# A change to a kernel

A Trainium2 kernel in raw Bass. Each change is traced through the code before it is run; then its result is given, and at the end why.

## The inputs

From the reference program:

~~~python
kernel_name = 'mk_perceiver_d1_seqx_r8_d3f6a2'
~~~

The reference program's inputs, by name, type and shape:

~~~text
x: float32 [1, 128, 512]
ctx_4096: float32 [1, 2048, 512]
mask_BxSxS2_ff0: float32 [1, 128, 2048]
L0_xattn_wq: float32 [512, 4096]
L0_xattn_wk: float32 [512, 1024]
L0_xattn_wv: float32 [512, 1024]
L0_xattn_wo: float32 [4096, 512]
L0_attn_in_proj_w: float32 [18560, 512]
L0_attn_conv_w: float32 [10240, 1, 4]
L0_attn_conv_b: float32 [10240]
L0_attn_dt_bias: float32 [128]
L0_attn_A_log: float32 [128]
L0_attn_D: float32 [128]
L0_attn_norm_weight: float32 [8192]
L0_attn_out_proj_w: float32 [512, 8192]
L0_ffn_weight_quantized: int32 [131072]
L0_ffn_weight_scales: float32 [512, 32]
L0_ffn_weight_zero_points: int32 [512, 32]
L0_ffn_bias: float32 [512]
~~~

## The kernel

This version passes the check below. Parts that the changes do not touch are left out, as marked.

~~~python
from contextlib import ExitStack
import numpy as np
import concourse.bass as bass
from concourse import mybir
F32 = mybir.dt.float32
F32R = mybir.dt.float32r
I32 = mybir.dt.int32
ALU = mybir.AluOpType
ACT = mybir.ActivationFunctionType
X_AXIS = mybir.AxisListType.X
P = 128
DM = 512
KC = DM // P
# ... lines 14 to 19 left out
INTER = 8192
CH = INTER // 512
# ... lines 22 to 26 left out
BCC = 4
XT_TILES = INTER // P + 4 * BCC
NG = 8
QG = 32
PAIRS = (slice(0, KC // 2), slice(KC // 2, KC))
HALVES = (slice(0, DM // 2), slice(DM // 2, DM))
# ... lines 33 to 36 left out
def at_least(eng, sem, count):
    if not isinstance(count, int) or count > 0:
        eng.wait_ge(sem, count)
def keep_wait_apart(eng):
    eng.nop(nofuse=True)
def build(nc, x, mask, ctx_t, rope_k_cos, rope_k_sin, rope_q_cos, rope_q_sin, wk, wv, wq, wo, w_dt, w_bc,
          w_hs, w_gate, w_out, conv_w, conv_b, dt_bias, a_log, d_skip, norm_w, q_packed, q_scale, q_zero,
          q_bias, out):
    with ExitStack() as whole:
        def sb(name, shape, dt=F32, scope=whole):
            return scope.enter_context(nc.sbuf_tensor(name, shape, dt))
        xres = sb("xres", [P, DM])
        for_q = ExitStack()
        qx_lo = sb("qx_lo", [P, KC, P], F32R, for_q)
        qx_hi = sb("qx_hi", [P, KC, P], F32R, for_q)
        for_q.close()
        xn = sb("xn", [P, DM])
        bias_bc = sb("bias_bc", [P, DM])
# ... lines 55 to 65 left out
        attn = ExitStack()
# ... lines 67 to 77 left out
        third = ExitStack()
# ... lines 79 to 82 left out
        third.close()
        diagonal = ExitStack()
        diag_hi = sb("diag_hi", [P, HG, P], F32R, diagonal)
        diagonal.close()
# ... lines 87 to 93 left out
        arriving = ExitStack()
        wk_raw = sb("wk_raw", [P, KC, DH], F32, arriving)
        wv_raw = sb("wv_raw", [P, KC, DH], F32, arriving)
        wqo_raw = sb("wqo_raw", [P, KC, 512], F32, arriving)
        arriving.close()
# ... lines 99 to 111 left out
        stage = ExitStack()
        ctx_raw = sb("ctx_raw", [P, KB, KC, 512], F32, stage)
        stage.close()
        output = ExitStack()
        sb("probs_of_three", [P, HG - 1, SK], F32, output)
        attn_hi = sb("attn_hi", [P, HG, P], F32R, output)
        attn_lo = sb("attn_lo", [P, HG, P], F32R, output)
        output.close()
        turned = ExitStack()
        probs_r = sb("probs_r", [P, HG, SK], F32R, turned)
        diag_lo = probs_r[:, :, 0:P]
        turned.close()
        probs = sb("probs", [P, HG, SK], F32, attn)
        attn.close()
        mam = ExitStack()
        arriving = ExitStack()
        w_gate_sb = sb("w_gate_sb", [P, 2, KC, 512], F32, arriving)
# ... lines 129 to 135 stand in the diff
        cb = sb("cb", [P, XT_TILES], F32, mam)
        nw = sb("nw", [P, INTER // P], F32, mam)
        d_bc = sb("d_bc", [P, MH], F32, mam)
        dtb_bc = sb("dtb_bc", [P, MH], F32, mam)
        alog_bc = sb("alog_bc", [P, MH], F32, mam)
        scale_sb = sb("scale_sb", [P, KC, QG], F32, mam)
        zero_sb = sb("zero_sb", [P, KC, QG], I32, mam)
        packed = sb("packed", [P, KC, DM // 2], I32, mam)
        after_decay = ExitStack()
        digits = sb("digits", [P, KC, DM // 2, 2], I32, after_decay)
        weights = sb("weights", [P, KC, DM], F32, after_decay)
        wT = sb("wT", [P, KC, DM], F32, after_decay)
        after_decay.close()
        decay = sb("decay", [P, MH, P], F32, mam)
        pre = ExitStack()
        bc_acc = sb("bc_acc", [P, 4 * BCC, P], F32, pre)
# ... lines 152 to 158 stand in the diff
        dt_x = sb("dt_x", [P, MH], F32, mam)
        dt_t = sb("dt_t", [P, 4, MH], F32, mam)
        dt = sb("dt", [P, MH], F32, mam)
        a_dt = sb("a_dt", [P, MH], F32, mam)
        x_dt = sb("x_dt", [P, 2, HC, PH], F32, mam)
        x_skip = sb("x_skip", [P, 2, 512], F32, mam)
        gate = sb("gate", [P, 2, 512], F32, mam)
        y = sb("y", [P, 2, 512], F32, mam)
        conv = sb("conv", [P, 2, 4, P], F32, mam)
        hsT = sb("hsT", [P, 2, 4, P], F32, mam)
        pre = ExitStack()
        steps_hi = sb("steps_hi", [P, HC, P], F32R, pre)
        steps_lo = sb("steps_lo", [P, HC, P], F32R, pre)
# ... lines 172 to 179 stand in the diff
        square_sum = sb("square_sum", [P, 2], F32, mam)
        ms = sb("ms", [P, 1], F32, mam)
        ms_eps = sb("ms_eps", [P, 1], F32, mam)
        group_scale = sb("group_scale", [P, 1], F32, mam)
        mam.close()
        bank = [whole.enter_context(nc.psum_tensor(f"bank{i}", [P, 512], F32)) for i in range(8)]
        ring_a = bank[0:4]
        ring_b = bank[4:6]
        pv_bank, oq_bank = bank[6], bank[7]
        dt_bank = bank[1]
        bc_bank = [bank[0], bank[2], bank[3], bank[4]]
        segsum_bank = [bank[5], bank[6], bank[7], bank[1]]
        def ygT_bank(t, last_chunk):
            return bank[3] if last_chunk and t >= 2 else bank[5]
        names = """consts_ready below_ready ones_r_ready below_r_ready x_in mask_in tables_in bias_in wk_in wv_in
            wq_in wo_in out_stored xres_half_added norm_stats norm_agg norm_eps norm_rstd xn_ready xnT_mm xnT_ready
            qx_hi_ready qx_lo_ready first_wq_hi first_wq_lo wq_hi_ready wq_lo_ready wo_hi_ready wo_lo_ready
            attn_hi_ready attn_lo_ready ctx_hi_ready ctx_lo_ready wk_hi_ready wk_lo_ready wv_hi_ready wv_lo_ready
            kproj_ready krope_mul krope_add k_hi_ready k_lo_ready qproj_ready qrope_mul qrope_add qT_mm qT_hi_ready
            qT_lo_ready vproj_ready v_copied vT_mm v_hi_ready v_lo_ready scores_ready scores_masked neg_max_ready
            probs_ready pT_mm pt_hi_ready pt_lo_ready pv_ready inv_sum_ready inv_hi_ready inv_lo_ready diag_ready
            bcast_mm bcast_ready attn_out_ready oproj_ready res_added small_in dequant_in dt_in gate_in0 gate_in1
            hs_in0 hs_in1 wout_in0 wout_in1 dt_mm dt_step dt_act neg_a a_dt_ready bc_mm bc_tap bc_tap_added bc_conv
# ... lines 203 to 209 stand in the diff
        first_ctx_in = [whole.enter_context(nc.semaphore(f"first_ctx_in{i}")) for i in range(2)]
        ctx_in = [whole.enter_context(nc.semaphore(f"ctx_in{b}")) for b in range(KB)]
        rope_k_in = [whole.enter_context(nc.semaphore(f"rope_k_in{b}")) for b in range(KB)]
        gate_in, hs_in, wout_in = ([s[f"{n}{i}"] for i in range(2)] for n in ("gate_in", "hs_in", "wout_in"))
        block = whole.enter_context(nc.Block())
        @block.sync
        def _(sp):
            sp.dma_start(xres[:, :], x).then_inc(s["x_in"], 16)
            sp.dma_start(wk_raw[:, :, :], wk[0]).then_inc(s["wk_in"], 16)
# ... lines 219 to 224 left out
            for i, two in enumerate(PAIRS):
# ... lines 226 to 258 left out
            for i in range(BCC):
                ring, sem = (w_gate_sb, gate_in) if i < 2 else (w_out_sb, wout_in)
# ... lines 261 to 263 left out
            for dst, src in ((dtb_bc, dt_bias), (alog_bc, a_log), (d_bc, d_skip)):
                sp.dma_start(dst[:, :], src.partition_broadcast(P)).then_inc(s["small_in"], 16)
            sp.dma_start(cw[:, :, :], conv_w).then_inc(s["small_in"], 16)
            sp.dma_start(cb[:, :], conv_b).then_inc(s["small_in"], 16)
            sp.dma_start(nw[:, :], norm_w).then_inc(s["small_in"], 16)
# ... lines 269 to 277 left out
            for i in range(2):
                sp.wait_ge(s["bc_mm"], i + 3)
                sp.dma_start(w_out_sb[:, i, :, :], w_out[i]).then_inc(wout_in[i], 16)
            def refill(n, i, hs, gate, out_w):
# ... lines 282 to 288 left out
                if out_w:
                    sp.wait_ge(s["out_mm"], c)
                    sp.dma_start(w_out_sb[:, 1 - i, :, :], w_out[c + 1]).then_inc(wout_in[1 - i], 16)
# ... lines 292 to 295 left out
            with sp.Fori(1, CH // 2 - 2) as n:
                refill(n, 0, True, True, True)
                refill(n, 1, True, True, True)
            refill(CH // 2 - 2, 0, True, True, True)
            refill(CH // 2 - 2, 1, False, True, True)
            refill(CH // 2 - 1, 0, False, False, True)
            for i, cols in enumerate(HALVES):
                sp.wait_ge(s["ffn_added"], i + 1)
                sp.dma_start(out[:, cols], xres[:, cols]).then_inc(s["out_stored"], 16)
            sp.wait_ge(s["out_stored"], 32)
        @block.tensor
        def _(pe):
            def pairs(dst, left_hi, left_lo, right_hi, right_lo, first, last):
                pe.matmul(dst, left_hi, right_hi, start=first, stop=False)
                pe.matmul(dst, left_hi, right_lo, start=False, stop=False)
                return pe.matmul(dst, left_lo, right_hi, start=False, stop=last)
# ... lines 312 to 316 left out
            def first_head(g):
                return isinstance(g, int) and g == 0
            def project_k_block(g, b):
# ... lines 320 to 323 left out
                for c in range(KC):
                    if first_head(g):
                        pe.wait_ge(s["ctx_lo_ready"], 2 * b + c // 2 + 1 if b < 2 else b + 3)
                    last = pairs(ring_a[b][:, :], wk_hi[:, c, :], wk_lo[:, c, :],
# ... lines 328 to 330 left out
            def project_q(g):
                if first_head(g):
                    pe.wait_ge(s["qx_lo_ready"], 1)
                for c in range(KC):
# ... lines 335 to 338 left out
                    last = pairs(oq_bank[:, :], qx_hi[:, c, :], qx_lo[:, c, :], wqo_hi[:, c, :], wqo_lo[:, c, :],
# ... lines 340 to 356 left out
            def project_v_block(g, b):
# ... lines 358 to 360 left out
                for c in range(KC):
                    last = pairs(ring_a[b][:, :], wv_hi[:, c, :], wv_lo[:, c, :],
# ... lines 363 to 378 left out
            def scores(g):
                pe.wait_ge(s["qT_lo_ready"], g + 1)
                for h in range(HG):
                    for b in range(KB):
# ... lines 383 to 388 left out
                        pairs(ring_a[b][:, :], qT_hi[:, h, :], qT_lo[:, h, :], k_hi[:, b * 512:(b + 1) * 512],
# ... lines 390 to 404 left out
            def attend(g, last_head):
                for t in range(KT + 2):
# ... lines 407 to 412 left out
                    if t == sum_steps(last_head)[2]:
                        if first_head(g) or not isinstance(g, int):
# ... lines 415 to 422 left out
                    if t >= 2:
                        j = t - 2
                        pe.wait_ge(s["pt_lo_ready"], KT * g + j + 1)
                        last = pairs(pv_bank[:, :], v_hi[:, j, :], v_lo[:, j, :], pt_hi[j % 3], pt_lo[j % 3],
                                     j == 0, j == KT - 1)
                last.then_inc(s["pv_ready"], 1)
            def project_out(g):
                pe.wait_ge(s["wo_lo_ready"], g + 1)
                pe.wait_ge(s["attn_lo_ready"], g + 1)
                for h in range(HG):
                    last = pairs(oq_bank[:, :], attn_hi[:, h, :], attn_lo[:, h, :], wqo_hi[:, h, :], wqo_lo[:, h, :],
# ... lines 434 to 462 left out
            for dst, cols in zip((oq_bank, bank[0]), HALVES):
                for h in range(HG):
                    pe.wait_ge(s["attn_lo_ready"], G + h // 2)
                    last = pairs(dst[:, 0:DM // 2], attn_hi[:, h, :], attn_lo[:, h, :], wqo_hi[:, h, cols],
                                 wqo_lo[:, h, cols], h == 0, h == HG - 1)
# ... lines 468 to 474 left out
            def project_transposed(dst, w, done):
                for t in range(4):
                    for c in range(KC):
                        last = pe.matmul(dst[:, t * P:(t + 1) * P], w[:, c, t * P:(t + 1) * P], xnT[:, c, :],
                                         start=c == 0, stop=c == KC - 1)
                last.then_inc(done, 1)
            for i in range(BCC):
                ring, sem = (w_gate_sb, gate_in) if i < 2 else (w_out_sb, wout_in)
                pe.wait_ge(sem[i % 2], 16)
                project_transposed(bc_bank[i], ring[:, i % 2, :, :], s["bc_mm"])
            def segment_sums(n):
                for j in range(2):
                    at_least(pe, s["decay_ready"], 4 * n + j - 3)
# ... lines 488 to 495 left out
                for j in range(2):
                    at_least(pe, s["decay_ready"], 4 * n + j - 1)
# ... lines 498 to 500 left out
                              start=True, stop=True).then_inc(s["odd_mm"], 1)
            pe.wait_ge(s["below_r_ready"], 1)
            segment_sums(0)
            with pe.Fori(1, CH // 2) as n:
                segment_sums(n)
            def hs_step(n, i):
                pe.wait_ge(hs_in[i], 16 * n + 16)
                if not (isinstance(n, int) and n == 0):
# ... lines 509 to 536 stand in the diff
                if not last_chunk and not (isinstance(n, int) and n == 0):
                    hs_step(n + i, 1 - i)
                pe.wait_ge(s["hs_act"], c + 1)
                at_least(pe, s["x_ready"], c)
                for t in range(4):
                    last = pe.transpose(bank[3][:, t * P:(t + 1) * P], hsT[:, i, t, :], ident[:, :])
                last.then_inc(s["hsT_mm"], 1)
                if first:
                    pe.wait_ge(s["xnT_lo_ready"], 1)
                    pe.wait_ge(s["first_gate_lo"], 2)
                else:
                    pe.wait_ge(s["gate_lo_ready"], c)
                at_least(pe, s["gate_act"], c)
                for k in range(KC):
                    last = pairs(bank[2][:, :], xnT_hi[:, k, :], xnT_lo[:, k, :], w_gate_hi[:, k, :],
# ... lines 552 to 554 left out
                pe.wait_ge(s["m_ready"], c + 1)
                at_least(pe, s["y_sum"], c)
                for h in range(HC):
                    last = pe.matmul(bank[4][:, h * PH:(h + 1) * PH], m_t[:, i, h, :], x_dt[:, i, h, :],
                                     start=True, stop=True)
                last.then_inc(s["y_mm"], 1)
                if not first:
                    out_step(n + i - 1, 1 - i)
                else:
# ... lines 564 to 570 stand in the diff
                last.then_inc(s["ygT_mm"], 1)
            pe.wait_ge(s["bc_tap"], 4)
            pe.wait_ge(s["bc_conv"], 4)
            hs_step(0, 0)
            pe.wait_ge(s["decay_ready"], 2 * CH)
            hs_step(0, 1)
            pe.wait_ge(s["bc_act_ready"], BCC)
            pe.wait_ge(s["decay_ready"], 2 * CH)
            for g in range(G):
                last = pe.matmul(bank[5 + g // 4][:, (g % 4) * P:(g % 4 + 1) * P], bc_act[:, g, :], bc_act[:, 8 + g, :],
                                 start=True, stop=True)
            last.then_inc(s["g_mm"], 1)
# ... lines 583 to 585 left out
            with pe.Fori(1, CH // 2 - 1) as n:
                chunk_step(n, 0, False, False)
                chunk_step(n, 1, False, False)
            chunk_step(CH // 2 - 1, 0, False, False)
            chunk_step(CH // 2 - 1, 1, False, True)
            out_step(CH // 2 - 1, 1)
            def transpose_weights(c):
                for o in range(KC):
                    last = pe.transpose(bank[1 + c][:, o * P:(o + 1) * P], weights[:, o, c * P:(c + 1) * P],
# ... lines 595 to 603 left out
            for dst, cols in zip((bank[5], bank[0]), HALVES):
                for c in range(KC):
                    pe.wait_ge(s["wT_ready"], c + 1)
                    last = pe.matmul(dst[:, 0:DM // 2], xnT[:, c, :], wT[:, c, cols], start=c == 0, stop=c == KC - 1)
                last.then_inc(s["ffn_mm"], 1)
        @block.scalar
        def _(act):
            def wq_high(g):
                act.wait_ge(s["wq_in"], 16 * (g + 1))
                act.activation(wqo_hi[:, :, :], wqo_raw[:, :, :], ACT.Copy).then_inc(s["wq_hi_ready"], 1)
            def wo_high(g):
                act.wait_ge(s["wo_in"], 16 * (g + 1))
                act.activation(wqo_hi[:, :, :], wqo_raw[:, :, :], ACT.Copy).then_inc(s["wo_hi_ready"], 1)
            def attn_high(g):
                act.wait_ge(s["attn_out_ready"], g + 1)
                act.activation(attn_hi[:, :, :].rearrange("p h t -> p (h t)"), probs[:, 1, 0:512], ACT.Copy)\
                    .then_inc(s["attn_hi_ready"], 1)
            def q_high(g):
                act.wait_ge(s["qT_mm"], g + 1)
                act.activation(qT_hi[:, :, :].rearrange("p h t -> p (h t)"), ring_b[0][:, :], ACT.Copy)\
                    .then_inc(s["qT_hi_ready"], 1)
            def k_high(g, b):
                act.wait_ge(s["krope_add"], KB * g + b + 1)
                act.activation(k_hi[:, b * 512:(b + 1) * 512], rope_a[:, (b + 1) % 2, :], ACT.Copy)\
# ... lines 628 to 635 left out
            def v_copy(g, b):
# ... lines 637 to 640 left out
                act.activation(rope_b[:, b % 2, :], ring_a[b][:, :], ACT.Copy).then_inc(s["v_copied"], 1)
            def v_high(g, b):
                act.wait_ge(s["vT_mm"], KB * g + b + 1)
                act.activation(v_hi[:, 4 * b:4 * b + 4, :].rearrange("p t d -> p (t d)"), ring_b[b % 2][:, :],
                               ACT.Copy).then_inc(s["v_hi_ready"], 1)
            def v_rest(g):
                for b in range(KB - 1):
                    v_high(g, b)
                    if b == 0 and not (isinstance(g, int) and g == 0):
# ... lines 650 to 664 left out
            def pt_high(g, last_head):
                for t in range(KT):
# ... lines 667 to 671 left out
                    act.activation(pt_hi[t % 3], ring_b[(t + 1) % 2][:, :], ACT.Copy).then_inc(s["pt_hi_ready"], 1)
                    if t == sum_steps(last_head)[3]:
                        act.wait_ge(s["bcast_mm"], g + 1)
                        act.activation(probs[:, 2, 0:512], oq_bank[:, :], ACT.Copy).then_inc(s["bcast_ready"], 1)
                if not last_head:
                    v_copy(g + 1, 1)
            def ctx_high(b, pieces=slice(0, KC)):
                act.activation(ctx_hi[:, pieces, b * 512:(b + 1) * 512], ctx_raw[:, b, pieces, :], ACT.Copy)\
                    .then_inc(s["ctx_hi_ready"], 1)
            act.wait_ge(first_ctx_in[0], 16)
            ctx_high(0, PAIRS[0])
            act.wait_ge(s["xnT_mm"], 1)
            act.activation(qx_hi[:, :, :].rearrange("p c t -> p (c t)"), oq_bank[:, :], ACT.Copy)\
                .then_inc(s["qx_hi_ready"], 1)
            act.wait_ge(first_ctx_in[1], 16)
            ctx_high(0, PAIRS[1])
            act.wait_ge(s["wq_in"], 16)
            for two, done in zip(PAIRS, (s["first_wq_hi"], s["wq_hi_ready"])):
                act.activation(wqo_hi[:, two, :], wqo_raw[:, two, :], ACT.Copy).then_inc(done, 1)
            act.wait_ge(ctx_in[1], 16)
            ctx_high(1, PAIRS[0])
            ctx_high(1, PAIRS[1])
# ... lines 694 to 717 left out
            for i in range(2):
                act.wait_ge(s["attn_out_ready"], G + i)
                act.activation(attn_hi[:, 2 * i:2 * i + 2, :].rearrange("p h t -> p (h t)"),
                               probs[:, 1, 256 * i:256 * (i + 1)], ACT.Copy).then_inc(s["attn_hi_ready"], 1)
            act.wait_ge(s["xnT_mm"], 2)
            act.activation(xnT[:, :, :].rearrange("p c t -> p (c t)"), oq_bank[:, :], ACT.Copy)\
                .then_inc(s["xnT_ready"], 1)
            act.wait_ge(s["xnT_ready"], 1)
            act.activation(xnT_hi[:, :, :], xnT[:, :, :], ACT.Copy).then_inc(s["xnT_hi_ready"], 1)
# ... lines 727 to 732 left out
            for i in range(BCC):
                act.wait_ge(s["bc_mm"], i + 1)
                for t in range(4):
                    tile = 4 * i + t
                    act.activation(bc_acc[:, tile, :], bc_bank[i][:, t * P:(t + 1) * P], ACT.Identity,
                                   bias=cb[:, INTER // P + tile:INTER // P + tile + 1],
                                   scale=cw[:, INTER // P + tile, 3:4]).then_inc(s["bc_tap"], 1)
            def decays(n):
                for i in range(2):
                    for j in range(2):
                        act.wait_ge(s["odd_mm" if i else "even_mm"], 2 * n + j + 1)
                        act.activation(
                            decay[:, bass.ds(16 * n + 8 * i + 4 * j, 4), :].rearrange("p h l -> p (h l)"),
                            segsum_bank[2 * i + j][:, :], ACT.Exp).then_inc(s["decay_ready"], 1)
            decays(0)
            with act.Fori(1, CH // 2) as n:
                decays(n)
            for i in range(BCC):
                act.wait_ge(s["bc_conv"], 4 * (i + 1))
                act.activation(bc_act[:, 4 * i:4 * i + 4, :].rearrange("p t l -> p (t l)"),
                               bc_acc[:, 4 * i:4 * i + 4, :].rearrange("p t l -> p (t l)"), ACT.Silu)\
                    .then_inc(s["bc_act_ready"], 1)
# ... lines 755 to 768 stand in the diff
                if not (isinstance(n, int) and n == 0):
                    act.wait_ge(s["hs_act"], c - 1)
                for t in range(4):
                    act.activation(conv[:, i, t, :], bank[i][:, t * P:(t + 1) * P], ACT.Identity,
                                   bias=cb[:, bass.ds(4 * c + t, 1)],
                                   scale=cw[:, bass.ds(4 * c + t, 1), 3:4].rearrange("p a b -> p (a b)"))\
                        .then_inc(s["hs_tap"], 1)
            def silu_step(n, i):
                c = 2 * n + i
                act.wait_ge(s["hs_conv"], 12 * (c + 1))
                if not (isinstance(n, int) and n == 0):
# ... lines 780 to 782 left out
            def chunk_act(n, i, last_chunk):
                c = 2 * n + i
                if not last_chunk:
                    tap_step(n + i, 1 - i)
                act.wait_ge(s["gate_mm"], c + 1)
                if not (isinstance(n, int) and n == 0):
                    act.wait_ge(s["y_gated"], c - 1)
                act.activation(gate[:, i, :], bank[2][:, :], ACT.Silu).then_inc(s["gate_act"], 1)
# ... lines 791 to 797 stand in the diff
                if not (isinstance(n, int) and n == 0 and i == 0):
                    act.wait_ge(s["square_ready"], c)
# ... lines 800 to 809 stand in the diff
            silu_step(0, 0)
            chunk_act(0, 0, False)
            chunk_act(0, 1, False)
            with act.Fori(1, CH // 2 - 1) as n:
                chunk_act(n, 0, False)
                chunk_act(n, 1, False)
            chunk_act(CH // 2 - 1, 0, False)
            chunk_act(CH // 2 - 1, 1, True)
            for c in range(KC):
                if c == 2:
                    act.wait_ge(s["xnT_mm"], 3)
                    act.activation(xnT[:, :, :].rearrange("p c t -> p (c t)"), oq_bank[:, :], ACT.Copy)\
                        .then_inc(s["xnT_ready"], 1)
                act.wait_ge(s["wT_mm"], c + 1)
                act.activation(wT[:, c, :], bank[1 + c][:, :], ACT.Copy).then_inc(s["wT_ready"], 1)
        @block.vector
        def _(dve):
# ... lines 827 to 830 left out
            def layer_norm(n):
# ... lines 832 to 834 left out
                dve.tensor_scalar(xn[:, :], xres[:, :], mean_var[:, 0:1], rstd[:, 0:1], ALU.subtract, ALU.mult)\
                    .then_inc(s["xn_ready"], 1)
            def k_rotate(g, b):
                blk, slot = slice(b * 512, (b + 1) * 512), (b + 1) % 2
                dve.wait_ge(s["kproj_ready"], KB * g + b + 1)
                if b == 0 and not (isinstance(g, int) and g == 0):
# ... lines 841 to 846 left out
                dve.tensor_tensor(rope_a[:, slot, :], ring_a[b][:, :], cos_k[:, blk], ALU.mult)
                dve.tensor_tensor(rope_b[0:64, slot, :], ring_a[b][64:128, :], sin_k[64:128, blk], ALU.mult)
                dve.tensor_tensor(rope_b[64:128, slot, :], ring_a[b][0:64, :], sin_k[0:64, blk], ALU.mult)\
# ... lines 850 to 853 left out
            def q_rotate(g):
# ... lines 855 to 859 left out
                dve.tensor_tensor(rope_a[:, 0, :].rearrange("p (h d) -> p h d", d=DH // 2),
                                  oq_bank[:, :].rearrange("p (h d) -> p h d", d=DH // 2), cos, ALU.mult)
                dve.scalar_tensor_tensor(qb[:, :, 0, :], q[:, :, 1, :], -1.0, sin, ALU.mult, ALU.mult)
                dve.tensor_tensor(qb[:, :, 1, :], q[:, :, 0, :], sin, ALU.mult).then_inc(s["qrope_mul"], 1)
# ... lines 864 to 866 left out
            def q_low(g):
                dve.wait_ge(s["qT_hi_ready"], g + 1)
                dve.tensor_tensor(qT_lo[:, :, :].rearrange("p h t -> p (h t)"), ring_b[0][:, :],
                                  qT_hi[:, :, :].rearrange("p h t -> p (h t)").bitcast(F32), ALU.subtract)\
# ... lines 871 to 878 left out
            def v_low(g, b):
                dve.wait_ge(s["v_hi_ready"], KB * g + b + 1)
                dve.tensor_tensor(v_lo[:, 4 * b:4 * b + 4, :].rearrange("p t d -> p (t d)"), ring_b[b % 2][:, :],
                                  v_hi[:, 4 * b:4 * b + 4, :].rearrange("p t d -> p (t d)").bitcast(F32),
                                  ALU.subtract).then_inc(s["v_lo_ready"], 1)
# ... lines 884 to 887 left out
            def mask_scores(g):
                for h in range(HG):
                    for b in range(KB):
# ... lines 891 to 893 left out
                        dve.tensor_tensor_reduce(
                            out=probs[:, h, b * 512:(b + 1) * 512], in0=ring_a[b][:, :],
                            in1=mask_sb[:, b * 512:(b + 1) * 512], scale=1.0, scalar=LOWEST, op0=ALU.add, op1=ALU.max,
# ... lines 897 to 902 left out
            def inverse_sums(g, last_head):
# ... lines 904 to 911 left out
                dve.tensor_scalar(inv_hi[:, :], inv_sum[:, :], 1.0, None, ALU.mult).then_inc(s["inv_hi_ready"], 1)
                dve.wait_ge(s["inv_hi_ready"], g + 1)
                dve.tensor_tensor(inv_lo[:, :], inv_sum[:, :], inv_hi[:, :].bitcast(F32), ALU.subtract)\
                    .then_inc(s["inv_lo_ready"], 1)
                dve.wait_ge(s["k_lo_ready"], KB * (g + (1 if last_head else 2)))
                dve.tensor_tensor(diag_hi[:, :, :], ident[:, :].unsqueeze(1).broadcast_to([P, HG, P]),
                                  inv_hi[:, :].bitcast(F32).unsqueeze(2).broadcast_to([P, HG, P]), ALU.mult)
            def inverse_sums_low(g):
                dve.wait_ge(s["inv_lo_ready"], g + 1)
                dve.wait_ge(s["pT_mm"], KT * g + 1)
                dve.tensor_tensor(diag_lo, ident[:, :].unsqueeze(1).broadcast_to([P, HG, P]),
                                  inv_lo[:, :].bitcast(F32).unsqueeze(2).broadcast_to([P, HG, P]), ALU.mult)\
                    .then_inc(s["diag_ready"], 1)
            def pt_low(g, last_head):
                for t in range(KT):
                    dve.wait_ge(s["pt_hi_ready"], KT * g + t + 1)
                    dve.tensor_tensor(pt_lo[t % 3], ring_b[(t + 1) % 2][:, :], pt_hi[t % 3].bitcast(F32), ALU.subtract)\
# ... lines 929 to 933 left out
            def scale_out(g):
                dve.wait_ge(s["bcast_ready"], g + 1)
                dve.wait_ge(s["pv_ready"], g + 1)
                dve.tensor_tensor(probs[:, 1, 0:512], pv_bank[:, :], probs[:, 2, 0:512], ALU.mult)\
# ... lines 938 to 942 left out
            def attn_low(g):
                dve.wait_ge(s["attn_hi_ready"], g + 1)
                dve.tensor_tensor(attn_lo[:, :, :].rearrange("p h t -> p (h t)"), probs[:, 1, 0:512],
                                  attn_hi[:, :, :].rearrange("p h t -> p (h t)").bitcast(F32), ALU.subtract)\
# ... lines 947 to 951 left out
            def ctx_low(b, i, pieces=slice(0, KC)):
                dve.wait_ge(s["ctx_hi_ready"], i)
                dve.tensor_tensor(ctx_lo[:, pieces, b * 512:(b + 1) * 512], ctx_raw[:, b, pieces, :],
                                  ctx_hi[:, pieces, b * 512:(b + 1) * 512].bitcast(F32), ALU.subtract)\
# ... lines 956 to 959 left out
            ctx_low(0, 1, PAIRS[0])
            dve.wait_ge(s["qx_hi_ready"], 1)
            dve.tensor_tensor(qx_lo[:, :, :].rearrange("p c t -> p (c t)"), oq_bank[:, :],
                              qx_hi[:, :, :].rearrange("p c t -> p (c t)").bitcast(F32), ALU.subtract)\
                .then_inc(s["qx_lo_ready"], 1)
            ctx_low(0, 2, PAIRS[1])
            for two, high, low in zip(PAIRS, ("first_wq_hi", "wq_hi_ready"), ("first_wq_lo", "wq_lo_ready")):
                dve.wait_ge(s[high], 1)
                dve.tensor_tensor(wqo_lo[:, two, :], wqo_raw[:, two, :], wqo_hi[:, two, :].bitcast(F32), ALU.subtract)\
                    .then_inc(s[low], 1)
            ctx_low(1, 3, PAIRS[0])
            ctx_low(1, 4, PAIRS[1])
# ... lines 972 to 996 left out
            for i in range(2):
                two = slice(256 * i, 256 * (i + 1))
                dve.tensor_tensor(probs[:, 1, two], pv_bank[:, two], probs[:, 2, two], ALU.mult)\
                    .then_inc(s["attn_out_ready"], 1)
            for i in range(2):
                two = slice(2 * i, 2 * i + 2)
                dve.wait_ge(s["attn_hi_ready"], G + i)
                dve.tensor_tensor(attn_lo[:, two, :].rearrange("p h t -> p (h t)"), probs[:, 1, 256 * i:256 * (i + 1)],
                                  attn_hi[:, two, :].rearrange("p h t -> p (h t)").bitcast(F32), ALU.subtract)\
                    .then_inc(s["attn_lo_ready"], 1)
            for half, src in enumerate((oq_bank, bank[0])):
                cols = HALVES[half]
                dve.wait_ge(s["o_half_mm"], half + 1)
                dve.tensor_tensor(xres[:, cols], xres[:, cols], src[:, 0:DM // 2], ALU.add)\
# ... lines 1011 to 1017 left out
            dve.scalar_tensor_tensor(dt_t[:, 0, :], dt_x[:, :], -1.0, dt_x[:, :], ALU.mult, ALU.min)\
                .then_inc(s["dt_step"], 1)
            dve.wait_ge(s["xnT_hi_ready"], 1)
            dve.tensor_tensor(xnT_lo[:, :, :], xnT[:, :, :], xnT_hi[:, :, :].bitcast(F32), ALU.subtract)\
# ... lines 1022 to 1032 left out
            dve.tensor_tensor(dt_t[:, 2, :], dt_t[:, 2, :], dt[:, :], ALU.mult).then_inc(s["dt_step"], 1)
# ... lines 1034 to 1036 left out
            dve.tensor_tensor(dt_t[:, 2, :], dt_t[:, 2, :], dt_t[:, 1, :], ALU.mult).then_inc(s["dt_step"], 1)
# ... lines 1038 to 1042 left out
            dve.scalar_tensor_tensor(a_dt[:, :], dt[:, :], -1.0, alog_bc[:, :], ALU.mult, ALU.mult)\
# ... lines 1044 to 1047 left out
            dve.tensor_tensor(a_lo[:, :], a_dt[:, :], a_hi[:, :].bitcast(F32), ALU.subtract)\
                .then_inc(s["a_lo_ready"], 1)
            dve.wait_ge(s["a_lo_ready"], 1)
            def steps_half(n, j):
# ... lines 1052 to 1054 left out
                for part, a_part in ((steps_hi, a_hi), (steps_lo, a_lo)):
                    last = dve.tensor_tensor(part[:, half, :], upper[:, :].unsqueeze(1).broadcast_to([P, 4, P]),
                                             a_part[:, heads].bitcast(F32).unsqueeze(2).broadcast_to([P, 4, P]),
                                             ALU.mult)
                last.then_inc(s["steps_even"], 1)
            def bc_taps(i, steps_between=()):
                dve.wait_ge(s["bc_tap"], 4 * (i + 1))
                for k in range(1, TAPS):
                    if k > 1:
                        dve.wait_ge(s["bc_tap_added"], 4 * (2 * i + k - 1))
                    for t in range(4):
                        tile = 4 * i + t
                        dve.scalar_tensor_tensor(
                            bc_acc[:, tile, k:], bc_bank[i][:, t * P:t * P + P - k],
                            cw[:, INTER // P + tile, TAPS - 1 - k:TAPS - k], bc_acc[:, tile, k:], ALU.mult, ALU.add)\
# ... lines 1070 to 1078 left out
            bc_taps(2, [(n, j) for n in range(2, CH // 2) for j in range(2)])
            bc_taps(3)
            def make_gm():
                dve.wait_ge(s["g_mm"], 1)
                for j in range(2):
                    dve.tensor_tensor(gm[:, 4 * j:4 * j + 4, :],
                                      bank[5 + j][:, :].rearrange("p (g l) -> p g l", g=4),
                                      upper[:, :].unsqueeze(1).broadcast_to([P, 4, P]), ALU.mult)\
                        .then_inc(s["gm_ready"], 1)
            def digits_of_weights():
                dve.wait_ge(s["dequant_in"], 48)
                dve.wait_ge(s["m_ready"], CH // 2)
# ... lines 1091 to 1094 left out
            def subtract_zeros(rows):
                dve.wait_ge(s["digits_ready"], 2)
                for o in rows:
                    dve.tensor_tensor(weights[:, o, :].rearrange("p (g k) -> p g k", g=QG),
                                      digits[:, o, :, :].rearrange("p (g k) two -> p g (k two)", g=QG),
                                      zero_sb[:, o, :].unsqueeze(2).broadcast_to([P, QG, DM // QG]), ALU.subtract)\
                        .then_inc(s["digits_off"], 1)
            def scale_weights():
                dve.wait_ge(s["digits_off"], KC)
                for o in range(KC):
                    last = dve.tensor_tensor(weights[:, o, :].rearrange("p (g k) -> p g k", g=QG),
                                             weights[:, o, :].rearrange("p (g k) -> p g k", g=QG),
                                             scale_sb[:, o, :].unsqueeze(2).broadcast_to([P, QG, DM // QG]), ALU.mult)
                last.then_inc(s["weights_ready"], 1)
            def gate_low(n, i):
# ... lines 1110 to 1123 stand in the diff
                for k in range(1, TAPS):
                    if k > 1:
                        dve.wait_ge(s["hs_conv"], 12 * c + 4 * (k - 1))
                    for t in range(4):
                        w = cw[:, bass.ds(4 * c + t, 1), TAPS - 1 - k:TAPS - k].rearrange("p a b -> p (a b)")
                        dve.scalar_tensor_tensor(conv[:, i, t, k:], bank[i][:, t * P:t * P + P - k], w,
                                                 conv[:, i, t, k:], ALU.mult, ALU.add).then_inc(s["hs_conv"], 1)
            def add_group(n):
                dve.wait_ge(s["out_mm"], 2 * (n + 1))
                dve.wait_ge(s["scale_ready"], n + 1)
                dve.scalar_tensor_tensor(xres[:, :], bank[6][:, :], group_scale[:, 0:1], xres[:, :], ALU.mult, ALU.add)\
                    .then_inc(s["out_added"], 1)
                dve.wait_ge(s["out_added"], n + 1)
            def chunk_dve(n, i, first_group, last_chunk):
                c = 2 * n + i
                last_but_one = isinstance(n, int) and n == CH // 2 - 1 and i == 0
                dve.wait_ge(s["hsT_mm"], c + 1)
                if not first_group:
                    dve.wait_ge(s["y_mm"], c - 1)
                hs = bank[3][:, :].rearrange("p (h d) -> p h d", h=HC)
                dve.tensor_tensor(x_dt[:, i, :, :], hs, dt[:, bass.ds(HC * c, HC)].unsqueeze(2)
                                  .broadcast_to([P, HC, PH]), ALU.mult)
                dve.tensor_tensor(x_skip[:, i, :].rearrange("p (h d) -> p h d", h=HC), hs,
# ... lines 1147 to 1153 stand in the diff
                    conv_step(n + i, 1 - i)
                dve.wait_ge(s["y_mm"], c + 1)
                dve.wait_ge(s["x_ready"], c + 1)
                if not first_group:
                    dve.wait_ge(s["ygT_mm"], c - 1)
                    dve.wait_ge(s["square_ready"], c - 1)
                dve.tensor_tensor(y[:, i, :], bank[4][:, :], x_skip[:, i, :], ALU.add).then_inc(s["y_sum"], 1)
                dve.wait_ge(s["y_sum"], c + 1)
# ... lines 1162 to 1177 stand in the diff
            make_gm()
            dve.wait_ge(s["gate_hi_ready"], 1)
            dve.tensor_tensor(w_gate_lo[:, 0, PAIRS[1], :], w_gate_sb[:, 0, PAIRS[1], :],
                              w_gate_hi[:, PAIRS[1], :].bitcast(F32), ALU.subtract).then_inc(s["first_gate_lo"], 1)
            chunk_dve(0, 0, True, False)
            chunk_dve(0, 1, True, False)
            with dve.Fori(1, CH // 2 - 1) as n:
                chunk_dve(n, 0, False, False)
                chunk_dve(n, 1, False, False)
            digits_of_weights()
            chunk_dve(CH // 2 - 1, 0, False, False)
            chunk_dve(CH // 2 - 1, 1, False, True)
            scale_weights()
            dve.wait_ge(s["scale_ready"], CH // 2)
            for half, src in enumerate((bank[6], bank[0])):
                cols = HALVES[half]
                dve.wait_ge(s["out_half_mm"], half + 1)
                dve.scalar_tensor_tensor(xres[:, cols], src[:, 0:DM // 2], group_scale[:, 0:1], xres[:, cols],
                                         ALU.mult, ALU.add).then_inc(s["xres_half_added"], 1)
# ... lines 1197 to 1202 left out
            for half, src in enumerate((bank[5], bank[0])):
                cols = HALVES[half]
                dve.wait_ge(s["ffn_mm"], half + 1)
                dve.tensor_tensor(xres[:, cols], xres[:, cols], src[:, 0:DM // 2], ALU.add)\
                    .then_inc(s["ffn_added"], 1)
        @block.gpsimd
        def _(pool):
# ... lines 1210 to 1214 left out
            def split_weight(raw, hi, lo, arrived, hi_done, lo_done, g):
# ... lines 1216 to 1219 left out
                pool.tensor_tensor(lo[:, :, :], raw[:, :, :], hi[:, :, :].bitcast(F32), ALU.subtract)\
                    .then_inc(lo_done, 1)
            def k_low(g):
                for b in range(KB):
                    blk = slice(b * 512, (b + 1) * 512)
                    pool.wait_ge(s["k_hi_ready"], KB * g + b + 1)
                    pool.tensor_tensor(k_lo[:, blk], rope_a[:, (b + 1) % 2, :], k_hi[:, blk].bitcast(F32),
                                       ALU.subtract)\
# ... lines 1228 to 1232 left out
            def wqo_low(hi_ready, done, g):
                pool.wait_ge(hi_ready, g + 1)
                pool.tensor_tensor(wqo_lo[:, :, :], wqo_raw[:, :, :], wqo_hi[:, :, :].bitcast(F32), ALU.subtract)\
# ... lines 1236 to 1260 left out
            def steps_odd_chunk(n):
                for j in range(2):
                    if not (isinstance(n, int) and n == 0):
                        pool.wait_ge(s["odd_mm"], 2 * n + j - 1)
                    pool.tensor_tensor(
                        steps[:, 4 * j:4 * j + 4, :], upper[:, :].unsqueeze(1).broadcast_to([P, 4, P]),
                        a_dt[:, bass.ds((2 * n + 1) * HC + 4 * j, 4)].unsqueeze(2).broadcast_to([P, 4, P]),
                        ALU.mult).then_inc(s["steps_odd"], 1)
            pool.wait_ge(s["a_dt_ready"], 1)
# ... lines 1270 to 1279 stand in the diff
                    pool.wait_ge(s["gm_ready"], 2)
                    pool.wait_ge(s["decay_ready"], 2 * CH)
                else:
                    pool.wait_ge(s["y_mm"], c - 1)
                pool.tensor_tensor(m_t[:, i, :, :], decay[:, bass.ds(HC * c, HC), :], gm[:, :, :], ALU.mult)\
                    .then_inc(s["m_ready"], 1)
            def group_norm(n):
                pool.wait_ge(s["square_ready"], 2 * (n + 1))
                pool.tensor_tensor(ms[:, :], square_sum[:, 0:1], square_sum[:, 1:2], ALU.add).then_inc(s["ms_sum"], 1)
                pool.wait_ge(s["ms_sum"], n + 1)
                keep_wait_apart(pool)
                pool.tensor_scalar(ms_eps[:, :], ms[:, :], NG / INTER, EPS, ALU.mult, ALU.add)\
                    .then_inc(s["ms_eps_ready"], 1)
                pool.wait_ge(s["ms_eps_ready"], n + 1)
                at_least(pool, s["out_added"], n)
                pool.tensor_tensor(group_scale[:, :], ms_eps[:, :], half_neg[:, :], ALU.pow)\
                    .then_inc(s["scale_ready"], 1)
            pool.wait_ge(s["gate_hi_ready"], 1)
            pool.tensor_tensor(w_gate_lo[:, 0, PAIRS[0], :], w_gate_sb[:, 0, PAIRS[0], :],
                               w_gate_hi[:, PAIRS[0], :].bitcast(F32), ALU.subtract).then_inc(s["first_gate_lo"], 1)
            decay_products(0, 0)
# ... lines 1301 to 1314 stand in the diff
def _rope_tables():
    freq = _F(1.0) / _F(10000.0) ** (np.arange(0, DH, 2, dtype=_F) / _F(DH))
    angle = np.arange(SK, dtype=_F)[:, None] * freq[None, :].astype(_F)
    cos, sin = np.cos(angle.astype(np.float64)), np.sin(angle.astype(np.float64))
    k_cos = np.concatenate([cos.T, cos.T]).astype(_F)
    k_sin = np.concatenate([sin.T, -sin.T]).astype(_F)
    q_scale = 1.0 / np.sqrt(float(DH))
    return k_cos, k_sin, (cos[:P] * q_scale).astype(_F), (sin[:P] * q_scale).astype(_F)
def kernel(**inputs):
# ... lines 1324 to 1331 left out
    laid = {
# ... lines 1333 to 1339 left out
        "wo": a["L0_xattn_wo"].reshape(G, HG, DH, DM).transpose(0, 2, 1, 3),
# ... lines 1341 to 1344 left out
        "w_out": a["L0_attn_out_proj_w"].T.reshape(CH, 4, P, DM).transpose(0, 2, 1, 3),
# ... lines 1346 to 1351 left out
        "q_packed": a["L0_ffn_weight_quantized"].reshape(KC, P, DM // 2).transpose(1, 0, 2),
# ... lines 1353 to 1361 left out
    args.append(nc.dram_tensor("out_x", (P, DM), F32, kind="ExternalOutput").ap())
    build(nc, *args)
    r = run_bass_kernel_spmd(nc, [arrays], core_ids=[0])
    return r.results[0]["out_x"].reshape(1, P, DM)
~~~

## The check

Each version is built for the chip and then run in the instruction-level simulator with its race detector on. The run must end, and the outputs must be finite and agree with the reference within bounds. A version can fail by a data race, a semaphore race, a deadlock, NaN or inf, wrong values, a read of memory that it has not written, or a refusal by the build. The simulator fills memory that was never written with NaN and refuses most reads of bytes that still belong to an earlier tile.

## Change 1, to the kernel above

~~~diff
--- before.py
+++ after.py
@@ -129,7 +129,6 @@
         w_out_sb = sb("w_out_sb", [P, 2, KC, 512], F32, arriving)
         arriving.close()
         w_gate_lo = sb("w_gate_lo", [P, 2, KC, 512], F32R, mam)
-        w_out_lo = sb("w_out_lo", [P, 2, KC, 512], F32R, mam)
         w_hs_sb = sb("w_hs_sb", [P, 2, KC, 512], F32, mam)
         w_dt_sb = sb("w_dt_sb", [P, KC, MH], F32, mam)
         cw = sb("cw", [P, XT_TILES, TAPS], F32, mam)
@@ -152,7 +151,6 @@
         bc_act = sb("bc_act", [P, 4 * BCC, P], F32, pre)
         pre.close()
         w_gate_hi = sb("w_gate_hi", [P, KC, 512], F32R, mam)
-        w_out_hi = sb("w_out_hi", [P, 2, KC, 512], F32R, mam)
         xnT_hi = sb("xnT_hi", [P, KC, P], F32R, mam)
         xnT_lo = sb("xnT_lo", [P, KC, P], F32R, mam)
         gm = sb("gm", [P, G, P], F32, mam)
@@ -172,8 +170,7 @@
         steps = sb("steps", [P, HC, P], F32, pre)
         pre.close()
         m_t = sb("m_t", [P, 2, HC, P], F32, mam)
-        y_gT_hi = sb("y_gT_hi", [P, 4, P], F32R, mam)
-        y_gT_lo = sb("y_gT_lo", [P, 4, P], F32R, mam)
+        y_gT = sb("y_gT", [P, 2, 4, P], F32, mam)
         below_r = sb("below_r", [P, P], F32R, mam)
         a_hi = sb("a_hi", [P, MH], F32R, mam)
         a_lo = sb("a_lo", [P, MH], F32R, mam)
@@ -203,7 +200,7 @@
             bc_act_ready steps_even steps_odd even_mm odd_mm a_hi_ready a_lo_ready decay_ready g_mm gm_ready
             digits_ready digits_off weights_ready wT_mm wT_ready hs_mm hs_tap hs_conv hs_act hsT_mm x_ready m_ready
             gate_mm gate_act y_mm y_sum y_gated square_ready xnT_hi_ready xnT_lo_ready gate_hi_ready gate_lo_ready
-            first_gate_lo wout_hi_ready wout_lo_ready last_wout_lo ygT_mm ygT_hi_ready ygT_lo_ready out_mm ms_sum
+            first_gate_lo ygT_mm ygT_ready out_mm ms_sum
             ms_eps_ready scale_ready out_added ffn_mm ffn_bias ffn_added o_half_mm out_half_mm last_exp
             last_sum_ready""".split()
         s = {n: whole.enter_context(nc.semaphore(n)) for n in names}
@@ -509,28 +506,26 @@
                     pe.wait_ge(s["hs_conv"], 12 * (2 * n + i - 1))
                 project_transposed(bank[i], w_hs_sb[:, i, :, :], s["hs_mm"])
             def out_step(n, i):
-                if isinstance(n, int) and n == CH // 2 - 1 and i == 1:
-                    pe.wait_ge(s["last_wout_lo"], 2)
-                else:
-                    pe.wait_ge(s["wout_lo_ready"], 2 * n + i + 1)
-                if not (isinstance(n, int) and n == CH // 2 - 1):
-                    pe.wait_ge(s["ygT_lo_ready"], 4 * (2 * n + i + 1))
+                last_group = isinstance(n, int) and n == CH // 2 - 1
+                pe.wait_ge(wout_in[i], 16 * n + 32)
+                if not last_group:
+                    pe.wait_ge(s["ygT_ready"], 4 * (2 * n + i + 1))
                 if i == 0:
                     at_least(pe, s["out_added"], n)
-                if isinstance(n, int) and n == CH // 2 - 1:
+                if last_group:
                     for dst, cols in zip((bank[6], bank[0]), HALVES):
                         for t in range(4):
-                            pe.wait_ge(s["ygT_lo_ready"], 4 * (2 * n + i) + t + 1)
-                            last = pairs(dst[:, 0:DM // 2], y_gT_hi[:, t, :], y_gT_lo[:, t, :], w_out_hi[:, i, t, cols],
-                                         w_out_lo[:, i, t, cols], i == 0 and t == 0, i == 1 and t == 3)
+                            pe.wait_ge(s["ygT_ready"], 4 * (2 * n + i) + t + 1)
+                            last = pe.matmul(dst[:, 0:DM // 2], y_gT[:, i, t, :], w_out_sb[:, i, t, cols],
+                                             start=i == 0 and t == 0, stop=i == 1 and t == 3)
                         if i == 1:
                             last.then_inc(s["out_half_mm"], 1)
                     if i == 0:
                         last.then_inc(s["out_mm"], 1)
                     return
                 for t in range(4):
-                    last = pairs(bank[6][:, :], y_gT_hi[:, t, :], y_gT_lo[:, t, :], w_out_hi[:, i, t, :],
-                                 w_out_lo[:, i, t, :], i == 0 and t == 0, i == 1 and t == 3)
+                    last = pe.matmul(bank[6][:, :], y_gT[:, i, t, :], w_out_sb[:, i, t, :],
+                                     start=i == 0 and t == 0, stop=i == 1 and t == 3)
                 last.then_inc(s["out_mm"], 1)
             def chunk_step(n, i, first, last_chunk):
                 c = 2 * n + i
@@ -564,7 +559,7 @@
                     hs_step(1, 0)
                 pe.wait_ge(s["y_gated"], c + 1)
                 if not (isinstance(n, int) and n == 0 and i == 0):
-                    pe.wait_ge(s["ygT_lo_ready"], 4 * c)
+                    pe.wait_ge(s["ygT_ready"], 4 * c)
                 for t in range(4):
                     last = pe.transpose(ygT_bank(t, last_chunk)[:, t * P:(t + 1) * P], y[:, i, t * P:(t + 1) * P],
                                         ident[:, :])
@@ -755,14 +750,6 @@
             def gate_high(n, i):
                 act.wait_ge(gate_in[i], 16 * n + 32)
                 act.activation(w_gate_hi[:, :, :], w_gate_sb[:, i, :, :], ACT.Copy).then_inc(s["gate_hi_ready"], 1)
-            def out_high(n, i):
-                act.wait_ge(wout_in[i], 16 * n + 32)
-                if isinstance(n, int) and n == 0:
-                    if i == 0:
-                        act.wait_ge(s["g_mm"], 1)
-                else:
-                    act.wait_ge(s["out_mm"], 2 * n + i - 1)
-                act.activation(w_out_hi[:, i, :, :], w_out_sb[:, i, :, :], ACT.Copy).then_inc(s["wout_hi_ready"], 1)
             def tap_step(n, i):
                 c = 2 * n + i
                 act.wait_ge(s["hs_mm"], c + 1)
@@ -791,7 +778,6 @@
                 if not last_chunk:
                     gate_high(n + i, 1 - i)
                     silu_step(n + i, 1 - i)
-                out_high(n, i)
                 act.wait_ge(s["y_gated"], c + 1)
                 if i == 0:
                     at_least(act, s["ms_sum"], n)
@@ -800,10 +786,10 @@
                 act.activation(bank[7][:, :], y[:, i, :], ACT.Square, accum_out=square_sum[:, i:i + 1])\
                     .then_inc(s["square_ready"], 1)
                 act.wait_ge(s["ygT_mm"], c + 1)
-                at_least(act, s["out_mm"], c)
+                at_least(act, s["out_mm"], c - 1)
                 for t in range(4):
-                    act.activation(y_gT_hi[:, t, :], ygT_bank(t, last_chunk)[:, t * P:(t + 1) * P], ACT.Identity,
-                                   scale=nw[:, bass.ds(4 * c + t, 1)]).then_inc(s["ygT_hi_ready"], 1)
+                    act.activation(y_gT[:, i, t, :], ygT_bank(t, last_chunk)[:, t * P:(t + 1) * P], ACT.Identity,
+                                   scale=nw[:, bass.ds(4 * c + t, 1)]).then_inc(s["ygT_ready"], 1)
             tap_step(0, 0)
             act.wait_ge(s["bc_act_ready"], BCC)
             gate_high(0, 0)
@@ -1110,14 +1096,6 @@
                 dve.wait_ge(s["gate_hi_ready"], 2 * n + i + 1)
                 dve.tensor_tensor(w_gate_lo[:, i, :, :], w_gate_sb[:, i, :, :], w_gate_hi[:, :, :].bitcast(F32),
                                   ALU.subtract).then_inc(s["gate_lo_ready"], 1)
-            def ygT_low(n, i, last_chunk=False):
-                c = 2 * n + i
-                for t in range(4):
-                    if last_chunk or t == 0:
-                        dve.wait_ge(s["ygT_hi_ready"], 4 * c + (2 * (t // 2 + 1) if last_chunk else 4))
-                    dve.scalar_tensor_tensor(y_gT_lo[:, t, :], ygT_bank(t, last_chunk)[:, t * P:(t + 1) * P],
-                                             nw[:, bass.ds(4 * c + t, 1)], y_gT_hi[:, t, :].bitcast(F32),
-                                             ALU.mult, ALU.subtract).then_inc(s["ygT_lo_ready"], 1)
             def conv_step(n, i):
                 c = 2 * n + i
                 dve.wait_ge(s["hs_tap"], 4 * (c + 1))
@@ -1147,7 +1125,6 @@
                                   d_bc[:, bass.ds(HC * c, HC)].unsqueeze(2).broadcast_to([P, HC, PH]), ALU.mult)\
                     .then_inc(s["x_ready"], 1)
                 if last_chunk:
-                    ygT_low(n, 0)
                     add_group(n - 1)
                     subtract_zeros((0, 1))
                 else:
@@ -1162,16 +1139,11 @@
                 dve.wait_ge(s["gate_act"], c + 1)
                 dve.tensor_tensor(y[:, i, :], y[:, i, :], gate[:, i, :], ALU.mult).then_inc(s["y_gated"], 1)
                 if last_chunk:
-                    dve.wait_ge(s["wout_hi_ready"], CH)
-                    dve.tensor_tensor(w_out_lo[:, 1, PAIRS[1], :], w_out_sb[:, 1, PAIRS[1], :],
-                                      w_out_hi[:, 1, PAIRS[1], :].bitcast(F32), ALU.subtract)\
-                        .then_inc(s["last_wout_lo"], 1)
                     subtract_zeros((2, 3))
                 else:
                     gate_low(n + i, 1 - i)
                 if last_but_one:
                     return
-                ygT_low(n, i, last_chunk)
                 if i == 0 and not first_group:
                     add_group(n - 1)
             conv_step(0, 0)
@@ -1270,10 +1242,6 @@
             steps_odd_chunk(0)
             with pool.Fori(1, CH // 2) as n:
                 steps_odd_chunk(n)
-            def out_low(n, i):
-                pool.wait_ge(s["wout_hi_ready"], 2 * n + i + 1)
-                pool.tensor_tensor(w_out_lo[:, i, :, :], w_out_sb[:, i, :, :], w_out_hi[:, i, :, :].bitcast(F32),
-                                   ALU.subtract).then_inc(s["wout_lo_ready"], 1)
             def decay_products(n, i):
                 c = 2 * n + i
                 if isinstance(n, int) and n == 0:
@@ -1301,14 +1269,8 @@
             decay_products(0, 1)
             with pool.Fori(1, CH // 2) as n:
                 decay_products(n, 0)
-                out_low(n - 1, 0)
                 decay_products(n, 1)
                 group_norm(n - 1)
-                out_low(n - 1, 1)
-            out_low(CH // 2 - 1, 0)
-            pool.wait_ge(s["wout_hi_ready"], CH)
-            pool.tensor_tensor(w_out_lo[:, 1, PAIRS[0], :], w_out_sb[:, 1, PAIRS[0], :],
-                               w_out_hi[:, 1, PAIRS[0], :].bitcast(F32), ALU.subtract).then_inc(s["last_wout_lo"], 1)
             group_norm(CH // 2 - 1)
             norm_scale(3)
 _F = np.float32
~~~

### Trace

1. Hunks in order.
 - Allocation 129: `w_out_lo` [P,2,KC,512] F32R is dropped after `arriving.close()`, in front of `w_hs_sb`.
 - Allocation 152: `w_out_hi` [P,2,KC,512] F32R is dropped between `w_gate_hi` and `xnT_hi`.
 - Allocation 172: `y_gT_hi` and `y_gT_lo` [P,4,P] become one `y_gT` [P,2,4,P] F32.
 - Names: the wout hi/lo, last_wout_lo and ygT hi/lo semaphores go, and `ygT_ready` arrives.
 - PE `out_step`: waits on `wout_in[i]` and `ygT_ready`, one fp32 matmul per tile into bank 6 (and bank 0 in the last group). `chunk_step` waits on `ygT_ready`.
 - ACT: `out_high` goes; the ygT copy writes `y_gT[:, i, t, :]` after `out_mm` of c-1.
 - DVE: `ygT_low` and the last half of `w_out_lo` go.
 - Pool: `out_low` goes.

2. Operands of the new matmul. `y_gT[:, i, t, :]` is [128,128] F32 and `w_out_sb[:, i, t, :]` is [128,512] F32, both in SBUF; the output is one 2 KiB bank. The kept `project_transposed` also multiplies F32 by F32. The last group uses 256 columns. All legal.

3. `y_gT` slots. Chunk c writes slot c%2, last read by out_step c-2. Is that read finished? `at_least(act, s["out_mm"], c - 1)`: c=2 waits for 1, so out_step 0 is done; c=15 waits for 14, so 0 to 13 are done. Each non-final out_step adds one. Closed. The reader waits for `ygT_ready` 4(c+1), four increments per chunk: 4 at c=0, 64 at c=15 in steps of t. Closed.

4. `wout_in` values. The BC loads bring each slot to 16, `w_out[0]` and `w_out[1]` bring it to 32, and each later load adds 16. `pe.wait_ge(wout_in[i], 16 * n + 32)` gives 32 at n=0, 48 at n=1 and 144 at n=7. The refill for c+1 goes into slot 1-i after `sp.wait_ge(s["out_mm"], c)`, that is, after out_step c-1 has read that slot. By name, the w_out ring is correctly ordered.

5. Bank 5. The transpose of chunk c waits for `ygT_ready` 4c, which covers the ACT reads of chunk c-1; DVE no longer reads the bank. Closed. Bank 6: `add_group` still waits for `out_mm` 2(n+1), and out_step with i=0 waits for `out_added`. Closed.

6. Removed tensors also move addresses, since the scopes reuse bytes. In the old layout `arriving` holds `w_gate_sb` (2*4*512*4 = 16384 bytes per partition) and then `w_out_sb` (16384), and is closed while both names stay in use. The next allocations are `w_gate_lo` (16384) and `w_out_lo` (16384). These therefore take exactly the bytes of `w_gate_sb` and `w_out_sb`: the lo parts were subtracted in place, over the raw weights. `w_hs_sb` followed, beyond both.

7. In the new layout, with offset 0 at `w_gate_sb`: `w_gate_lo` is at 0 to 16383, and `w_hs_sb` (2*4*512*4 = 16384) comes next, at 16384 to 32767. That is exactly `w_out_sb`. Could another reservation separate them? The diff context prints `arriving.close()`, `w_gate_lo`, `w_hs_sb`, with nothing between. The reuse of closed bytes is confirmed elsewhere: `act.wait_ge(s["bc_act_ready"], BCC)` before `gate_high` guards `w_gate_hi` over `bc_acc`, and the removed `g_mm` wait guarded `w_out_hi` over `bc_act`.

8. Are the users of the two names ordered against each other? SP issues `w_out_sb[:, i]` from `w_out[i]` after `bc_mm` reaches i+3. PE reads `w_hs_sb[:, 0]` in hs_step(0,0), after `hs_in[0]` 16, `bc_tap` 4 and `bc_conv` 4. None of these waits on `wout_in`, and the DMA does not wait for `hs_mm` in its printed lines. The DMA of `w_out[0]` into slot 0 and the PE read of hs slot 0 hit the same bytes.
 The first hs loads are in left-out lines, but no placement helps. If the hs load lands first, the w_out load races with the PE read. If it comes later, the w_out data has to survive until out_step(0,0), which reads after `wout_in[0]` 32, and it would be overwritten.

9. A steady trip shows the same. The refill at c=3 (i=1) writes `w_out[4]` into slot 0 after `out_mm` 3. Within chunk_step c=3, PE runs `hs_step(n + i, 1 - i)`, which is hs_step(2,0) reading hs slot 0, before out_step(2). `out_mm` 3 therefore comes after that read is issued, so this particular write is late enough; but the hs slot-0 loads still overwrite the slot that out_step(2) reads directly. The hs refill's own wait is left out. PE's direct read in out_step has no tie to `hs_in`, so at least one pair remains unordered or corrupt. Semaphores on the two DMA streams are separate, and the Trainium skill's DMA page says that two DMAs are ordered only by waiting for a completion semaphore, not by their queue.

10. Second address shift, in `pre`. `bc_acc` is 8192 bytes and `bc_act` 8192. `w_gate_hi` (8192) covers `bc_acc`. Now `xnT_hi` (2048), `xnT_lo` (2048) and `gm` (4096) cover `bc_act`. ACT writes `xnT_hi` before the BC Silu, which then writes `bc_act[0:4]` over it. PE reads `xnT_hi` in the gate product after `bc_act_ready`: ordered, but holding Silu output. That alone gives PE the wrong operand.

11. The third scope: `m_t` 8192 plus `y_gT` 4096 matches the old 8192+2048+2048, so `below_r` does not move relative to `m_t`. Closed. Everything from `w_hs_sb` on also sits 16 KiB lower over attention tensors; the waits for those early loads are partly left out, so nothing is concluded.

12. Weighing. The logic by name is clean, but the removal of `w_out_lo` puts `w_hs_sb` on `w_out_sb`, with two DMA streams and PE reads sharing bytes without a common wait. The race detector should meet that before the final comparison. The `xnT_hi` overwrite would matter only if the run got that far. Forecast: a data race.

Verdict before the run: it fails with a data race (chance of passing: 3 in 100).

### Result

The version failed with a data race.

~~~text
RaceCondition: Single-core race (core 0)
WRITE(w_hs_sb) without proper synchronization with prior op WRITE(w_out_sb) that updates wout_in0 to 16, but this WRITE only waited on wout_in0 >= 0. Both are SDMA packets (numbered per (queue, engine) ring, over the whole run, in the order their producers registered them): prior is packets on HWDGE queue of SP (qSPDynamicHW) engines 0,1,2,3,4,5,6,7,8,9,10,11,12,13,14,15 (#51 on engine 0); current is packets on HWDGE queue of SP (qSPDynamicHW) engines 0,1,2,3,4,5,6,7,8,9,10,11,12,13,14,15 (#60 on engine 0): same ring (engine 0), but no packet from #51 up to (not including) #60 carries DMB or W [cut]
Prior Instruction I-118 :  SP DMACopy out=[dt.float32@w_out_sb_set:[[4096, 128], [1, 2048]]] in=[dt.float32@in_w_bc_set+524288:[[2048, 128], [1, 2048]]] queue=qSPDynamicHW mode=Copy oob_is_err=True cce_op=AluOpType.bypass single_packet=False ant_dge_precooked=True  update:S[wout_in0]+=16
Current Instruction I-128 :  SP DMACopy out=[dt.float32@w_hs_sb_set:[[4096, 128], [1, 2048]]] in=[dt.float32@in_w_hs_set:[[2048, 128], [1, 2048]]] queue=qSPDynamicHW mode=Copy oob_is_err=True cce_op=AluOpType.bypass single_packet=False ant_dge_precooked=True  update:S[hs_in0]+=16
~~~

## Trying a fix

Steps 7 and 8 found it: I-128 fills `w_hs_sb` on the bytes where I-118 put a `w_bc` block in `w_out_sb`, waiting on `wout_in0` >= 0, not 16. `w_out_sb` needs its own bytes; step 10's `xnT_hi` and `xnT_lo` must leave `bc_act`. The message is cut.

~~~diff
--- before.py
+++ after.py
@@ -127,7 +127,7 @@
         arriving = ExitStack()
         w_gate_sb = sb("w_gate_sb", [P, 2, KC, 512], F32, arriving)
-        w_out_sb = sb("w_out_sb", [P, 2, KC, 512], F32, arriving)
         arriving.close()
         w_gate_lo = sb("w_gate_lo", [P, 2, KC, 512], F32R, mam)
+        w_out_sb = sb("w_out_sb", [P, 2, KC, 512], F32, mam)
         w_hs_sb = sb("w_hs_sb", [P, 2, KC, 512], F32, mam)
         w_dt_sb = sb("w_dt_sb", [P, KC, MH], F32, mam)
@@ -152,4 +152,5 @@
         pre.close()
         w_gate_hi = sb("w_gate_hi", [P, KC, 512], F32R, mam)
+        sb("bc_act_bytes", [P, 2, KC, 512], F32, mam)
         xnT_hi = sb("xnT_hi", [P, KC, P], F32R, mam)
         xnT_lo = sb("xnT_lo", [P, KC, P], F32R, mam)
~~~

`w_out_sb` keeps its address and now owns it, so `w_hs_sb` returns above it. The 16384 reserved bytes cover `bc_act` and put `xnT_hi` and all later tensors back at their passing addresses; the space total equals the old one. The direct `wout_in` and `ygT_ready` waits have not run this far yet, but their counts close for both slots, with refills behind `out_mm`. A hidden ordering fault is the remaining, smaller risk. Chance of passing: 91 in 100.

The patched version passed the check.

The run confirms that the two hunks together pass; neither was tested alone, and the patched version was not run on a chip. The patch cures the fault. It gives up the 16384 bytes per partition that dropping `w_out_hi` had freed, while `w_out_sb` takes the place of `w_out_lo`. `bc_act` needs 8192 of the reserved bytes; the other 8192 keep later addresses unchanged. Allocating `bc_act` in `mam`, in front of `pre`, should also clear the second overlap; that was not run.

## Why change 1 failed

Rule, from the code and the message: bytes of a closed scope go to the next allocation, so two names over the same bytes need an order between their accesses in which each value is read for the last time before the other name overwrites it. Before the change, `w_out_lo` held those of `w_out_sb`, and `w_out_hi` held those of `bc_act`, guarded by the `g_mm` wait.

A chip would be harmed: the DMA page says two DMAs on one queue are not ordered in their writes, and even in order the hs weights would replace weights that PE reads under the other name.

The trace in hindsight. Step 7 decided it. Step 5's "DVE no longer reads the bank" holds only for the transposes of the chunks: `make_gm`, before them, and the last add to `xres`, after them, still read bank 5. Step 8 named a pair of DMA and PE read; the message reports two DMA writes, from the same overlap. Step 9's "the hs slot-0 loads still overwrite the slot" rests on left-out refill lines. Its "no tie to `hs_in`" is false: in the same chunk_step PE first runs hs_step(2,0), whose `pe.wait_ge(hs_in[i], 16 * n + 16)` waits for 48, so that hs load is ordered before out_step(2) reads, whichever weights the bytes then hold. Step 10's "ACT writes `xnT_hi` before the BC Silu" holds in the printed order; the patched version removes that overlap, but no run showed its effect. `gm` on the same bytes is harmless, since `make_gm` waits for `g_mm`. Step 11's "Everything from `w_hs_sb` on also sits 16 KiB lower" is false from `xnT_hi` on: with `w_out_hi` gone too, those tensors sat 32 KiB lower.

To carry over. When a tensor is removed from a layout that reuses closed scopes, add up which tensor slides onto each closed name still in use, and check the order of all their accesses, and that no value is overwritten before its last read.
